# Position of the first pair's query projection in the prologue ring sequence, across the tensor, scalar and vector engines

A Trainium2 kernel in raw Bass, reviewed for correctness before it was run.

## The reference

~~~python
import numpy as np
import jax
import jax.numpy as jnp
def _softmax(x, axis=-1):
    return jax.nn.softmax(x, axis=axis)
def _gelu(x):
    return jax.nn.gelu(x, approximate=True)
def _silu(x):
    return jax.nn.silu(x)
def _sigmoid(x):
    return jax.nn.sigmoid(x)
def _layernorm(x, axis=-1, eps=1e-05):
    m = jnp.mean(x, axis=axis, keepdims=True)
    v = jnp.var(x, axis=axis, keepdims=True)
    return (x - m) / jnp.sqrt(v + eps)
def _scatter_add(tgt, idx, src, axis=0):
    return tgt.at[idx].add(src)
def _segment_sum(src, seg, n):
    return jax.ops.segment_sum(src, seg, n)
kernel_name = 'mk_prb_d1_jaxref_r8_f9694c'
def setup_inputs(seed: int=0):
    np.random.seed(seed)
    _w = jnp.asarray
    def _L0_attn_setup():
        import jax, jax.numpy as jnp
        import numpy as np
        B, S, DIM, H, DH = (1, 1024, 256, 32, 64)
        W = 128
        CBS = 64
        NMEM = 4
        SCALE = DH ** (-0.5)
        def rms_norm(x, w):
            eps = jnp.finfo(x.dtype).eps
            return x * jax.lax.rsqrt(jnp.mean(x * x, axis=-1, keepdims=True) + eps) * w
        def local_attention(q, k, v):
            b, h, n, d = q.shape
            nb = n // W
            qb = q.reshape(b, h, nb, W, d)
            kb = k.reshape(b, h, nb, W, d)
            vb = v.reshape(b, h, nb, W, d)
            prev = lambda t: jnp.concatenate([jnp.zeros_like(t[:, :, :1]), t[:, :, :-1]], axis=2)
            kk = jnp.concatenate([prev(kb), kb], axis=3)
            vv = jnp.concatenate([prev(vb), vb], axis=3)
            sim = jnp.einsum('bhnid,bhnjd->bhnij', qb, kk) * SCALE
            qi = jnp.arange(nb)[:, None] * W + jnp.arange(W)[None, :]
            kj = (jnp.arange(nb)[:, None] - 1) * W + jnp.arange(2 * W)[None, :]
            dist = qi[:, :, None] - kj[:, None, :]
            allowed = (dist >= 0) & (dist <= W) & (kj[:, None, :] >= 0)
            sim = jnp.where(allowed[None, None], sim, -jnp.finfo(sim.dtype).max)
            attn = jax.nn.softmax(sim, axis=-1)
            out = jnp.einsum('bhnij,bhnjd->bhnid', attn, vv)
            return out.reshape(b, h, n, d)
        key = jax.random.key(seed)
        ks = jax.random.split(key, 12)
        di = H * DH
        f = lambda k, shape: jax.random.normal(k, shape, jnp.float32) * 0.02
        return dict(inp=jax.random.normal(ks[0], (B, S, DIM), jnp.float32), rms_w=jnp.ones((DIM,), jnp.float32), w_qkv=f(ks[1], (DIM, 3 * di)), k_pos=f(ks[2], (H, CBS, DH)), v_pos=f(ks[3], (H, CBS, DH)), kc_w=f(ks[4], (H, DH, DH, CBS)), kc_b=f(ks[5], (H, DH)), vc_w=f(ks[6], (H, DH, DH, CBS)), vc_b=f(ks[7], (H, DH)), mem_kv=f(ks[8], (2, H, NMEM, DH)), w_comb=f(ks[9], (DIM, 3 * H)), b_comb=jnp.zeros((3 * H,), jnp.float32), w_out=f(ks[10], (di, DIM)))
    _L0_attn_in = _L0_attn_setup()
    def _L0_ffn_setup():
        import jax, jax.numpy as jnp
        import numpy as np
        EPS = 1e-08
        def _bit_quant(w):
            scale = jnp.maximum(jnp.mean(jnp.abs(w)), EPS)
            w_ternary = jnp.clip(jnp.round(w / scale), -1.0, 1.0)
            return w + jax.lax.stop_gradient(w_ternary - w)
        key = jax.random.key(seed)
        k = jax.random.split(key, 5)
        emb, dff = (256, 1024)
        B, S = (4, 256)
        x = jax.random.normal(k[0], (B, S, emb), dtype=jnp.float32)
        w1 = jax.random.normal(k[1], (dff, emb), dtype=jnp.float32) * 0.02
        b1 = jax.random.normal(k[2], (dff,), dtype=jnp.float32) * 0.02
        w2 = jax.random.normal(k[3], (emb, dff), dtype=jnp.float32) * 0.02
        b2 = jax.random.normal(k[4], (emb,), dtype=jnp.float32) * 0.02
        return {'x': x, 'w1': w1, 'b1': b1, 'w2': w2, 'b2': b2}
    _L0_ffn_in = _L0_ffn_setup()
    _d = {'L0_attn_inp': _L0_attn_in['inp'], 'L0_attn_rms_w': _L0_attn_in['rms_w'], 'L0_attn_w_qkv': _L0_attn_in['w_qkv'], 'L0_attn_k_pos': _L0_attn_in['k_pos'], 'L0_attn_v_pos': _L0_attn_in['v_pos'], 'L0_attn_kc_w': _L0_attn_in['kc_w'], 'L0_attn_kc_b': _L0_attn_in['kc_b'], 'L0_attn_vc_w': _L0_attn_in['vc_w'], 'L0_attn_vc_b': _L0_attn_in['vc_b'], 'L0_attn_mem_kv': _L0_attn_in['mem_kv'], 'L0_attn_w_comb': _L0_attn_in['w_comb'], 'L0_attn_b_comb': _L0_attn_in['b_comb'], 'L0_attn_w_out': _L0_attn_in['w_out'], 'L0_ffn_w1': _L0_ffn_in['w1'], 'L0_ffn_b1': _L0_ffn_in['b1'], 'L0_ffn_w2': _L0_ffn_in['w2'], 'L0_ffn_b2': _L0_ffn_in['b2']}
    _x0 = _d['L0_attn_inp']
    _d['L0_attn_inp'] = jax.random.normal(jax.random.fold_in(jax.random.key(seed), 1), (1, 1024, 256), dtype=_x0.dtype)
    del _x0
    return _d
def reference(L0_attn_inp, L0_attn_rms_w, L0_attn_w_qkv, L0_attn_k_pos, L0_attn_v_pos, L0_attn_kc_w, L0_attn_kc_b, L0_attn_vc_w, L0_attn_vc_b, L0_attn_mem_kv, L0_attn_w_comb, L0_attn_b_comb, L0_attn_w_out, L0_ffn_w1, L0_ffn_b1, L0_ffn_w2, L0_ffn_b2):
    def _L0_attn_ref(inp, rms_w, w_qkv, k_pos, v_pos, kc_w, kc_b, vc_w, vc_b, mem_kv, w_comb, b_comb, w_out):
        import jax, jax.numpy as jnp
        import numpy as np
        B, S, DIM, H, DH = (1, 1024, 256, 32, 64)
        W = 128
        CBS = 64
        NMEM = 4
        SCALE = DH ** (-0.5)
        def rms_norm(x, w):
            eps = jnp.finfo(x.dtype).eps
            return x * jax.lax.rsqrt(jnp.mean(x * x, axis=-1, keepdims=True) + eps) * w
        def local_attention(q, k, v):
            b, h, n, d = q.shape
            nb = n // W
            qb = q.reshape(b, h, nb, W, d)
            kb = k.reshape(b, h, nb, W, d)
            vb = v.reshape(b, h, nb, W, d)
            prev = lambda t: jnp.concatenate([jnp.zeros_like(t[:, :, :1]), t[:, :, :-1]], axis=2)
            kk = jnp.concatenate([prev(kb), kb], axis=3)
            vv = jnp.concatenate([prev(vb), vb], axis=3)
            sim = jnp.einsum('bhnid,bhnjd->bhnij', qb, kk) * SCALE
            qi = jnp.arange(nb)[:, None] * W + jnp.arange(W)[None, :]
            kj = (jnp.arange(nb)[:, None] - 1) * W + jnp.arange(2 * W)[None, :]
            dist = qi[:, :, None] - kj[:, None, :]
            allowed = (dist >= 0) & (dist <= W) & (kj[:, None, :] >= 0)
            sim = jnp.where(allowed[None, None], sim, -jnp.finfo(sim.dtype).max)
            attn = jax.nn.softmax(sim, axis=-1)
            out = jnp.einsum('bhnij,bhnjd->bhnid', attn, vv)
            return out.reshape(b, h, n, d)
        b, n, _ = inp.shape
        x = rms_norm(inp, rms_w)
        q, k, v = jnp.split(x @ w_qkv, 3, axis=-1)
        split = lambda t: t.reshape(b, n, H, DH).transpose(0, 2, 1, 3)
        q, k, v = (split(q), split(k), split(v))
        nc = n // CBS
        kb = (k + jnp.tile(k_pos, (1, nc, 1))).reshape(b, H, nc, CBS, DH)
        vb = (v + jnp.tile(v_pos, (1, nc, 1))).reshape(b, H, nc, CBS, DH)
        ck = jnp.einsum('bhnti,hoit->bhno', kb, kc_w) + kc_b[None, :, None, :]
        cv = jnp.einsum('bhnti,hoit->bhno', vb, vc_w) + vc_b[None, :, None, :]
        ck = jnp.concatenate([jnp.broadcast_to(mem_kv[0], (b, H, NMEM, DH)), ck], axis=2)
        cv = jnp.concatenate([jnp.broadcast_to(mem_kv[1], (b, H, NMEM, DH)), cv], axis=2)
        csim = jnp.einsum('bhid,bhjd->bhij', q, ck) * SCALE
        cq_seq = jnp.arange(n)
        ck_seq = (jnp.arange(nc) + 1) * CBS - 1
        ck_seq = jnp.concatenate([jnp.full((NMEM,), -1, ck_seq.dtype), ck_seq])
        cmask = ck_seq[None, :] < cq_seq[:, None]
        csim = jnp.where(cmask[None, None], -jnp.finfo(csim.dtype).max, csim)
        cattn = jax.nn.softmax(csim, axis=-1)
        comp = jnp.einsum('bhij,bhjd->bhid', cattn, cv)
        local = local_attention(q, k, v)
        cw = jax.nn.sigmoid(x @ w_comb + b_comb).reshape(b, n, H, 3).transpose(0, 2, 1, 3)
        out = (cw[..., 0:1] + cw[..., 1:2]) * local + cw[..., 2:3] * comp
        out = out.transpose(0, 2, 1, 3).reshape(b, n, H * DH)
        return out @ w_out
    def _L0_ffn_ref(x, w1, b1, w2, b2):
        import jax, jax.numpy as jnp
        import numpy as np
        EPS = 1e-08
        def _bit_quant(w):
            scale = jnp.maximum(jnp.mean(jnp.abs(w)), EPS)
            w_ternary = jnp.clip(jnp.round(w / scale), -1.0, 1.0)
            return w + jax.lax.stop_gradient(w_ternary - w)
        w1q = _bit_quant(w1)
        w2q = _bit_quant(w2)
        h = jnp.einsum('bsd,fd->bsf', x, w1q) + b1
        h = jax.nn.gelu(h, approximate=False)
        return jnp.einsum('bsf,df->bsd', h, w2q) + b2
    x = L0_attn_inp
    xn = _layernorm(x, axis=-1)
    x = x + _L0_attn_ref(xn, L0_attn_rms_w, L0_attn_w_qkv, L0_attn_k_pos, L0_attn_v_pos, L0_attn_kc_w, L0_attn_kc_b, L0_attn_vc_w, L0_attn_vc_b, L0_attn_mem_kv, L0_attn_w_comb, L0_attn_b_comb, L0_attn_w_out) + _L0_ffn_ref(xn, L0_ffn_w1, L0_ffn_b1, L0_ffn_w2, L0_ffn_b2)
    return x
_drawn_inputs = setup_inputs
def setup_inputs(seed=0):
    import zlib
    import numpy as np
    out = dict(_drawn_inputs(seed))
    spreads = {'L0_attn_rms_w': (1.0, 0.6), 'L0_attn_b_comb': (0.0, 0.8)}
    factors = {'L0_attn_w_qkv': 8.0,
     'L0_attn_k_pos': 200.0,
     'L0_attn_v_pos': 8.0,
     'L0_attn_kc_w': 8.0,
     'L0_attn_kc_b': 200.0,
     'L0_attn_vc_w': 8.0,
     'L0_attn_vc_b': 200.0,
     'L0_attn_w_comb': 8.0,
     'L0_attn_w_out': 8.0,
     'L0_ffn_b1': 50.427,
     'L0_ffn_b2': 200.0}
    for name, (base, spread) in spreads.items():
        noise = np.random.default_rng([zlib.crc32(name.encode()), seed]).standard_normal(out[name].shape)
        drawn = base * np.exp(spread * noise) if base else spread * noise
        out[name] = jnp.asarray(drawn.astype(out[name].dtype))
    for name, factor in factors.items():
        out[name] = (out[name] * factor).astype(out[name].dtype)
    return out
~~~

## The kernel before

This version passed the check below.

Parts that the change does not touch are left out, as marked.

~~~python
from contextlib import ExitStack
import concourse.bass as bass
from concourse import mybir
F32 = mybir.dt.float32
F32R = mybir.dt.float32r
ALU = mybir.AluOpType
ACT = mybir.ActivationFunctionType
AX = mybir.AxisListType
P = 128
S, DIM, H, DH = 1024, 256, 32, 64
W = 128
CBS = 64
NB = S // CBS
T = S // P
KT = DIM // P
NP = H // 2
DFF = 1024
FT = DFF // P
SCALE = DH ** -0.5
NEG = -1e30
LN_EPS, RMS_EPS, Q_EPS = 1e-5, 1.1920929e-07, 1e-8
WARM = 18
ROUND = 1.5 * 2 ** 23
PRO_ITEMS = ([f"{n}{j}" for n in ("xr", "pos") for j in range(4)] + ["k0", "k1", "v0", "v1"]
             + [f"xn{j}" for j in range(4)] + ["q0", "q1", "t0", "t1", "g0", "g1"]
             + [f"{n}{j}" for n in ("w1", "w2") for j in range(4)])
FFN_ITEMS = [f"h{g}_{f}" for g in range(2) for f in range(FT)]
FFN_OUT = [f"f{g}_{j}" for g in range(2) for j in range(2)]
ORDER = PRO_ITEMS + [x for g in range(2) for x in FFN_ITEMS[g * FT:(g + 1) * FT] + FFN_OUT[g * 2:g * 2 + 2]]
RING0 = len(ORDER)
PAIR_ITEMS = ["k0", "k1", "v0", "v1", "q0", "q1", "c0", "c1", "t0", "t1"]
RING_PER_PAIR = len(PAIR_ITEMS)
assert RING0 % 2 == 0 and all(int(x[-1]) % 2 == n % 2 for n, x in enumerate(ORDER))
def layer(nc, inp, rms_w, w_qkv, k_pos, v_pos, kc_w, kc_b, vc_w, vc_b, w_comb, b_comb, w_out,
          w1, b1, w2, b2, out):
    with ExitStack() as ctx:
        def sb(name, shape, dtype=F32, at=ctx):
            return at.enter_context(nc.sbuf_tensor(name, shape, dtype))
        def sem(name):
            return ctx.enter_context(nc.semaphore(name))
        acc = sb("acc", [P, T, DIM])
        xr_h = sb("xr_h", [P, KT, S], F32R)
        xr_l = sb("xr_l", [P, KT, S], F32R)
        pw_h = sb("pw_h", [P, KT, 3, P], F32R)
        pw_l = sb("pw_l", [P, KT, 3, P], F32R)
        pos_T = sb("pos_T", [P, NP, 2, CBS])
        with ExitStack() as early:
            raw = sb("raw", [P, 8192], at=early)
        with ExitStack() as early:
            g_h = sb("g_h", [P, FT, 512], F32R, at=early)
            g_l = sb("g_l", [P, FT, 512], F32R, at=early)
        conv_w = [sb(f"conv_w{s}", [P, 2, DH, CBS]) for s in (1, 0)][::-1]
        proj_w = [sb(f"proj_w{s}", [P, KT, 3, P]) for s in range(2)]
        out_w = [sb(f"out_w{s}", [P, DIM]) for s in range(2)]
        conv_b = [sb(f"conv_b{s}", [P, P]) for s in range(2)]
        with ExitStack() as early:
            xn_h = sb("xn_h", [P, KT, S], F32R, at=early)
            xn_l = sb("xn_l", [P, KT, S], F32R, at=early)
        kqv1 = sb("kqv1", [P, 4, S])
        kz = [[sb(f"kz{s}{h}", [P, S]) for h in range(2)] for s in range(1)]
        kz.append([kqv1[:, 0], kqv1[:, 1]])
        q_T = [sb("q_T0", [P, S]), kqv1[:, 2]]
        v_T = sb("v_T", [P, S])
        v_tok = [sb("v_tok0", [P, T, P]), kqv1[:, 3].rearrange("p (t n) -> p t n", t=T)]
        kvb = sb("kvb", [P, CBS, 64])
        s_neg = sb("s_neg", [P, 2, 2, 2 * W])
        with ExitStack() as early:
            xr_xn = sb("xr_xn", [P, T, DIM], at=early)
            xr_T = sb("xr_T", [P, KT, S], at=early)
        with ExitStack() as early:
            w1_T = sb("w1_T", [P, KT, DFF], F32R, at=early)
            w2_T = sb("w2_T", [P, FT, DIM], F32R, at=early)
        prob = sb("prob", [P, 4, 2, 2 * W])
        turned_o = sb("turned_o", [P, 2, 2, 4 * P])
# ... lines 75 to 103 left out
        rms_c = sb("rms_c", [P, KT])
        b1_c = sb("b1_c", [P, FT])
        b2_r = sb("b2_r", [P, DIM])
        bc_r = sb("bc_r", [P, 3 * H])
# ... lines 108 to 112 left out
        xr = xc = xr_xn
        w1_s = raw[:, 0:2048].rearrange("p (j c) -> p j c", j=FT)
        w2_s = raw[:, 2048:4096].rearrange("p (j f) -> p j f", j=2)
        pos_raw = raw[:, 4096:6144].rearrange("p (h d) -> p h d", h=H)
# ... lines 117 to 120 left out
        bank = [ctx.enter_context(nc.psum_tensor(f"bank{n}", [P, 512], F32)) for n in range(8)]
# ... lines 122 to 154 left out
        FREE_SIM, FREE_EXP, FREE_PT, FREE_PV, FREE_Y, FREE_BANK = 2, 4, 4, 2, 3, 1
        def wait_filled(eng, k):
            eng.wait_ge(filled[k % 2], k // 2 + 1)
        def pro(name):
            return ORDER.index(name)
        class Pair:
            def __init__(self, i, s):
# ... lines 162 to 172 left out
        def _(sp):
# ... lines 174 to 207 left out
            load_outw(1, 1)
            sp.wait_ge(filled[1], pro("f1_1") // 2 + 1)
            load_conv(1, 1)
            def pair(i, s):
# ... lines 212 to 228 left out
        def _(pool):
# ... lines 230 to 290 left out
            def build(q, slot, kv):
                for h in range(2):
# ... lines 293 to 297 left out
                    pool.wait_ge(bd_ready, q * 4 + (2 * kv + h + 1))
            pool.wait_ge(emptied[0], pro("v0") // 2 + 1)
            pool.wait_ge(emptied[1], pro("pos3") // 2 + 1)
            build(0, 0, 0)
            build(0, 0, 1)
# ... lines 303 to 307 left out
            pool.wait_ge(b2_added, 4)
            pool.wait_ge(filled[1], pro("q1") // 2 + 1)
            split_weights(1, 0, 1)
            for b in range(2):
                pool.wait_ge(filled[b], pro(f"h1_{FT - 2 + b}") // 2 + 1)
            link(pool.memset(kz[1][0][64:128], 0.0))
            link(pool.memset(kz[1][1][0:64], 0.0))
            pool.sem_inc(consts, 1)
            def pair(i, s, prep, split):
# ... lines 317 to 329 left out
                for b in range(1, T):
                    scale(b)
                    if split and b == 2:
                        pool.wait_ge(filled[1], pr.ordinal("q1"))
                    if split and b in (2, 3):
                        split_high(s, i + 1, b - 2)
# ... lines 336 to 343 left out
        def _(pe):
            cnt = [0]
            def item_pro(name, fn):
                k = pro(name)
                if k >= 2:
                    pe.wait_ge(emptied[k % 2], k // 2)
                fn(ring[k % 2]).then_inc(filled[k % 2], 1)
            def tr4(blocks, idn=None):
# ... lines 352 to 356 left out
                return f
            def project(j, half):
                def f(ps):
                    parts = [(w, x, kt) for kt in range(KT) for w, x in ((pw_h, xr_h), (pw_l, xr_h), (pw_h, xr_l))]
                    for n, (w, x, kt) in enumerate(parts):
                        last = pe.matmul(ps[:], w[:, kt, j, :], x[:, kt, half * 512:half * 512 + 512],
                                         start=(n == 0), stop=(n == len(parts) - 1))
                    return last
                return f
            def v_back(half):
                return tr4([v_T[:, (4 * half + j) * P:(4 * half + j + 1) * P] for j in range(4)])
            def conv(slot, t0, t1):
                for t in range(t0, t1):
                    g = 64 * (t % 2)
                    last = pe.matmul(p_conv[g:g + 64, 0:128], kvb[:, t, :],
                                     conv_w[slot][:, :, :, t].rearrange("p a o -> p (a o)"),
                                     start=(t < 2), stop=(t >= CBS - 2), skip_group_check=True)
                return last
            pe.wait_ge(consts, 2)
            for _ in range(WARM):
                pe.matmul(p_y[:, 0:P], ident[:], ident[:], start=True, stop=True)
            for kt in range(KT):
                for half in range(2):
                    if kt == 0:
                        pe.wait_ge(xr_ready, 4 * half + 4)
                    item_pro(f"xr{2 * kt + half}", tr4([xr[:, 4 * half + j, kt * P:kt * P + P] for j in range(4)]))
            pe.wait_ge(pos_in, 32)
            for m in range(4):
                item_pro(f"pos{m}", tr4([pos_raw[:, 8 * m + 2 * j:8 * m + 2 * j + 2, :].rearrange("p h d -> p (h d)") for j in range(4)]))
            pe.wait_ge(x_split, 4)
            pe.wait_ge(w_split, 4)
            for half in range(2):
                item_pro(f"k{half}", project(1, half))
            for half in range(2):
                item_pro(f"v{half}", project(2, half))
            pe.wait_ge(wsum, 2)
            pe.matmul(p_y[:, 0:2], ones[:], wstat[:, 0:2], start=True, stop=True).then_inc(wtot, 1)
            pe.wait_ge(xn_ready, T)
            for kt in range(KT):
                for half in range(2):
                    item_pro(f"xn{2 * kt + half}", tr4([xc[:, 4 * half + j, kt * P:kt * P + P] for j in range(4)]))
            for half in range(2):
                item_pro(f"q{half}", project(0, half))
            for half in range(2):
                item_pro(f"t{half}", v_back(half))
            pe.wait_ge(small_in, 64)
            for g in range(2):
                def f(ps, g=g):
                    for j in range(4):
                        for kt in range(KT):
                            last = pe.matmul(ps[:, j * 96:(j + 1) * 96], xr_T[:, kt, (4 * g + j) * P:(4 * g + j + 1) * P],
                                             wcomb[:, kt], start=(kt == 0), stop=(kt == KT - 1))
                    return last
                item_pro(f"g{g}", f)
            pe.wait_ge(wq_ready, 1)
            for kt in range(KT):
                for half in range(2):
                    item_pro(f"w1{2 * kt + half}", tr4([w1_s[:, 4 * half + j, kt * P:kt * P + P] for j in range(4)]))
            pe.wait_ge(wq_ready, 2)
            for m in range(4):
                item_pro(f"w2{m}", tr4([w2_s[:, e, (2 * m + f) * P:(2 * m + f + 1) * P] for f in range(2) for e in range(2)]))
            for g in range(2):
                for b in range(2):
                    pe.wait_ge(emptied[b], pro(f"w2{2 + b}") // 2 + 1)
                for ft in range(FT):
                    def f(ps, g=g, ft=ft):
                        for kt in range(KT):
                            for x in (xn_h, xn_l):
                                last = pe.matmul(ps[:], w1_T[:, kt, ft * P:(ft + 1) * P], x[:, kt, g * 512:g * 512 + 512],
                                                 start=(kt == 0 and x is xn_h), stop=(kt == KT - 1 and x is xn_l))
                        return last
                    item_pro(f"h{g}_{ft}", f)
                for j in range(2):
                    def f(ps, g=g, j=j):
                        for m in range(2):
                            for ft in range(FT):
                                if j == m == 0:
                                    pe.wait_ge(g_split, FT * g + ft + 1)
                                for x in (g_h, g_l):
                                    last = pe.matmul(ps[:, m * DIM:(m + 1) * DIM], x[:, ft, (2 * j + m) * P:(2 * j + m + 1) * P],
                                                     w2_T[:, ft], start=(ft == 0 and x is g_h), stop=(ft == FT - 1 and x is g_l))
                        return last
                    item_pro(f"f{g}_{j}", f)
            pe.wait_ge(bd_ready, 4)
            pe.wait_ge(bd2_ready, 4)
            pe.wait_ge(conv_in[0], 64)
            conv(0, 0, CBS).then_inc(conv_done, 1)
            def sim(p, s, b):
                if b == 1:
                    pe.wait_ge(y_added, p * 4 + FREE_BANK)
                pe.wait_ge(sim_read, p * T + (b + 1))
                lo = (b - 1) * W if b else 0
                for h in range(2):
                    last = pe.matmul(p_sim[b % 2][:, h * 256 + (0 if b else W):(h + 1) * 256], q_T[s][:, b * P:(b + 1) * P],
                                     kz[s][h][:, lo:(b + 1) * W], start=True, stop=True)
                last.then_inc(sim_done, 1)
            def pair(i, s, prep):
                pr = Pair(i, s)
                p, nx = pr.p, pr.nxt
                def item(name, fn):
                    b = int(name[1])
                    ring_wait_free(pe, b, pr.ordinal(name) if prep else pr.ordinal_last(name))
                    fn(ring[b]).then_inc(filled[b], 1)
                def turn_probs(b):
                    pe.wait_ge(p_ready, p * T + (b + 1))
                    pe.wait_ge(pt_evac, p * T + (b + FREE_BANK))
                    for h in range(2):
                        for c in range(0 if b else 1, 2):
                            last = pe.transpose(p_pt[:, (2 * h + c) * P:(2 * h + c + 1) * P],
                                                prob[:, b % 4, h, c * W:(c + 1) * W], ident[:])
                    last.then_inc(pt_done, 1)
                def pv(b):
                    pe.wait_ge(pt_evac, p * T + (b + 1 + FREE_BANK))
                    for c in range(0 if b else 1, 2):
                        for h in range(2):
                            last = pe.matmul(p_o[64 * h:64 * h + 64, (b % 4) * P:(b % 4 + 1) * P],
                                             v_tok[s][:, b - 1 + c, 64 * h:64 * h + 64], prob_T[:, b % 2, 2 * h + c, :],
                                             start=False, stop=True, skip_group_check=True)
                    last.then_inc(pv_done, 1)
                def comp_out(half):
                    pe.wait_ge(emptied[half], pr.ordinal(f"c{half}") if prep else pr.ordinal_last(f"c{half}"))
                    pe.wait_ge(o_evac, p * 2 + (half + FREE_BANK))
                    pe.matmul(p_o[:], cv_bd[:], pc_T[:, half * 512:half * 512 + 512], start=True, stop=False,
                              skip_group_check=True)
                def y(j):
# ... lines 482 to 501 left out
                if prep:
                    pe.wait_ge(w_split, p * 4 + 8)
                    item("k0", project(1, 0))
                    item("k1", project(1, 1))
                pe.wait_ge(ckcv, p + 1)
                pe.wait_ge(pt_evac, p * T + FREE_BANK)
# ... lines 508 to 516 left out
                if prep:
                    item("v0", project(2, 0))
                    item("v1", project(2, 1))
                if prep:
                    item("q0", project(0, 0))
                    item("q1", project(0, 1))
                turn_probs(0)
                pe.wait_ge(pc_ready, p + 1)
                for half in range(2):
                    def f(ps, half=half):
                        for j in range(4):
                            last = pe.transpose(ps[0:96, j * P:(j + 1) * P],
                                                c_p[:, 4 * half + j].rearrange("p a n -> p (a n)").bitcast(F32), ident[:])
                        return last
                    item(f"c{half}", f)
                sim(p, s, 2)
                comp_out(0)
                for b in range(T):
                    if b:
                        turn_probs(b)
                        if b + 2 < T:
                            sim(p, s, b + 2)
                    if prep:
                        if b == 0:
                            for half in range(2):
                                pe.wait_ge(emptied[half], pr.ordinal(f"v{half}"))
                                item(f"t{half}", v_back(half))
                        else:
                            if b == 1:
                                pe.wait_ge(bd_ready, p * 4 + 8)
                                pe.wait_ge(bd2_ready, p * 4 + 8)
                                pe.wait_ge(conv_in[nx], (pr.nxt_use + 1) * 64)
                                pe.wait_ge(csim_read, p + 1)
                            conv(nx, 8 * (b - 1), 8 * b)
                    if b == 4:
                        comp_out(1)
                    pv(b)
                    if b in (5, 6):
                        y(b - 5)
                if prep:
                    conv(nx, 56, CBS).then_inc(conv_done, 1)
                    sim(p + 1, nx, 0)
                y(2)
                y(3)
            pe.wait_ge(consts, 5)
            sim(0, 0, 0)
            with pe.Fori(0, NP // 2 - 1) as i:
                pair(i, 0, True)
                pair(i, 1, True)
            pair(NP // 2 - 1, 0, True)
            pair(NP // 2 - 1, 1, False)
        @block.scalar
        def _(act):
            def item_pro(name):
                k = pro(name)
                assert k % 2 == 0
                act.wait_ge(filled[0], k // 2 + 1)
                return ring[0]
            def take(name, slot, ps, ins_wait=None):
                if name == "k0":
                    act.copy(kz[slot][0][0:64, 0:512], ps[0:64, :])
                    return act.copy(kz[slot][1][64:128, 0:512], ps[64:128, :])
                if name == "v0":
                    return act.copy(v_T[:, 0:512], ps[:])
                if name == "q0":
                    return act.mul(q_T[slot][:, 0:512], ps[:], SCALE)
                if name == "t0":
                    return act.copy(v_tok[slot][:, 0:4].rearrange("p b n -> p (b n)"), ps[:])
                return act.copy(pc_T[0:96, 0:512], ps[0:96, :])
            def load_table(func):
                act.activation(unused[:, 0:1], unused[:, 1:2], func)
            act.wait_ge(consts, 1)
            load_table(ACT.Sqrt)
            for r in range(2):
                act.wait_ge(rt_in, r + 1)
                act.activation(stat[:, 4 + r], stat[:, 2 + r], ACT.Sqrt).then_inc(rt_out, 1)
            act.wait_ge(rms_in, 16)
            for kt in range(KT):
                ps = item_pro(f"xr{2 * kt}")
                act.activation(xr_T[:, kt, 0:512], ps[:], ACT.Copy, scale=rms_c[:, kt:kt + 1]).then_inc(xr_T_ready, 1)
                act.activation(xr_h[:, kt, 0:512], ps[:], ACT.Copy, scale=rms_c[:, kt:kt + 1]).then_inc(emptied[0], 1)
            for m in range(4):
                wait_filled(act, pro(f"pos{m}"))
                act.copy(pos_T[:, 4 * m:4 * m + 4].rearrange("p a b c -> p (a b c)"), ring[m % 2][:]).then_inc(emptied[m % 2], 1)
            def abs_sums(n, w_s):
                act.wait_ge(w12_in, 32)
                for half in range(2):
                    part = w_s[:, 4 * half:4 * half + 4] if n == 0 else w_s[:, half:half + 1]
                    if n + half:
                        act.wait_ge(wabs, 2 * n + half)
                    act.activation(w_abs.rearrange("p (a b) -> p a b", a=part.shape[1]), part, ACT.Abs,
                                   accum_out=wstat[:, 4 + 2 * n + half:5 + 2 * n + half]).then_inc(wabs, 1)
            act.wait_ge(consts, 3)
            abs_sums(0, w1_s)
            take("k0", 0, item_pro("k0")).then_inc(emptied[0], 1)
            abs_sums(1, w2_s)
            take("v0", 0, item_pro("v0")).then_inc(emptied[0], 1)
            for kt in range(KT):
                for half in range(2):
                    wait_filled(act, pro(f"xn{2 * kt + half}"))
                    act.copy(xn_h[:, kt, 512 * half:512 * half + 512], ring[half][:]).then_inc(xn_h_ready, 1)
            for name in ("q0", "t0"):
                take(name, 0, item_pro(name)).then_inc(emptied[0], 1)
            ps = item_pro("g0")
            act.copy(sig[:, 0:4].rearrange("p b n -> p (b n)"), ps[:, 0:384]).then_inc(emptied[0], 1)
            load_table(ACT.Gelu)
            for kt in range(KT):
                act.activation(w1_T[:, kt, 0:512], item_pro(f"w1{2 * kt}")[:], ACT.Copy, bias=-ROUND).then_inc(emptied[0], 1)
            for m in (0, 2):
                act.activation(w2_T[:, 2 * m:2 * m + 2].rearrange("p f e -> p (f e)"), item_pro(f"w2{m}")[:],
                               ACT.Copy, bias=-ROUND).then_inc(emptied[0], 1)
            act.wait_ge(small_in, 64)
            act.wait_ge(bd_ready, 4)
            for g in range(2):
                for ft in range(FT):
                    k = pro(f"h{g}_{ft}")
                    n = FT * g + ft
                    wait_filled(act, k)
                    if n >= 4:
                        act.wait_ge(g_split, n - 3)
                    act.activation(g_f[ft % 4], ring[k % 2][:], ACT.Gelu, bias=b1_c[:, ft:ft + 1]).then_inc(emptied[k % 2], 1)
                    if ft % 2 == 0:
                        act.wait_ge(emptied[0], k // 2 + 1)
                        act.copy(g_h[:, ft], g_f[ft % 4]).then_inc(gh_ready, 1)
            act.wait_ge(glog, 1)
            act.activation(sig[:], sig[:], ACT.Exp, scale=-1.0).then_inc(gexp, 1)
            def exps(p, b):
                lo = 0 if b else W
                act.wait_ge(sim_read, p * T + (b + 1 + FREE_SIM))
                act.wait_ge(pt_done, p * T + (b + 1))
                for h in range(2):
                    act.activation(prob[:, b % 4, h, lo:], s_neg[:, b % 2, h, lo:], ACT.Exp, bias=ncol[:, b, h:h + 1],
                                   scale=-1.0, accum_out=lsum[:, b, h:h + 1]).then_inc(exp_done, 1)
            def pair(i, s, prep):
                pr = Pair(i, s)
                p = pr.p
                def evac(name):
                    act.wait_ge(filled[0], pr.ordinal(name) if prep else pr.ordinal_last(name))
                    take(name, s if name == "c0" else pr.nxt, ring[0]).then_inc(emptied[0], 1)
                def second_half(name):
                    act.wait_ge(filled[1], pr.ordinal(name))
                    if name == "k1":
                        act.wait_ge(bd2_ready, p * 4 + 6)
                        act.copy(kz[pr.nxt][0][0:64, 512:1024], ring[1][0:64, :])
                        last = act.copy(kz[pr.nxt][1][64:128, 512:1024], ring[1][64:128, :])
                    elif name == "v1":
                        last = act.copy(v_T[:, 512:1024], ring[1][:])
                    else:
                        last = act.mul(q_T[pr.nxt][:, 512:1024], ring[1][:], SCALE)
                    last.then_inc(emptied[1], 1)
                if prep:
                    evac("k0")
                act.wait_ge(csT_done, p + 1)
                act.copy(cs_T[:], p_pt[:, 0:256]).then_inc(csT_evac, 1)
                if prep:
                    second_half("k1")
                if prep:
                    evac("v0")
                act.wait_ge(cs_ready, p + 1)
                act.activation(c_e[:], c_s[:], ACT.Exp).then_inc(ce_ready, 1)
                if prep:
                    second_half("v1")
                exps(p, 1)
                if prep:
                    evac("q0")
                    second_half("q1")
                evac("c0")
                for b in range(T):
# ... lines 685 to 691 left out
                    if b == 0 and prep:
                        evac("t0")
                if prep:
                    exps(p + 1, 0)
# ... lines 696 to 704 left out
        def _(dve):
            n = [0]
            def link(ins):
                n[0] += 1
                ins.then_inc(dch, 1)
                dve.wait_ge(dch, n[0])
            def item_pro(name):
                k = pro(name)
                dve.wait_ge(filled[k % 2], k // 2 + 1)
                return ring[k % 2]
# ... lines 715 to 736 left out
            def evac_pro(name, dst, kt=None):
                ps = item_pro(name)
                if kt is None:
                    dve.tensor_copy(dst, ps[:]).then_inc(emptied[1], 1)
                else:
                    dve.tensor_scalar(dst, ps[:], rms_c[:, kt:kt + 1], None, ALU.mult).then_inc(emptied[1], 1)
            def take(name, slot, ps):
                if name == "k1":
                    dve.tensor_copy(kz[slot][0][0:64, 512:1024], ps[0:64, :])
                    return dve.tensor_copy(kz[slot][1][64:128, 512:1024], ps[64:128, :])
                if name == "v1":
                    return dve.tensor_copy(v_T[:, 512:1024], ps[:])
                if name == "q1":
                    return dve.tensor_scalar(q_T[slot][:, 512:1024], ps[:], SCALE, None, ALU.mult)
                if name == "t1":
                    return dve.tensor_copy(v_tok[slot][:, 4:8].rearrange("p b n -> p (b n)"), ps[:])
                return dve.tensor_copy(pc_T[0:96, 512:1024], ps[0:96, :])
# ... lines 754 to 761 left out
            for kt in range(KT):
                ps = item_pro(f"xr{2 * kt + 1}")
                dve.tensor_scalar(xr_T[:, kt, 512:1024], ps[:], rms_c[:, kt:kt + 1], None, ALU.mult).then_inc(xr_T_ready, 1)
                dve.tensor_scalar(xr_h[:, kt, 512:1024], ps[:], rms_c[:, kt:kt + 1], None, ALU.mult).then_inc(emptied[1], 1)
            dve.wait_ge(xr_T_ready, 4)
            for b in range(2):
                dve.wait_ge(emptied[b], pro(f"xr{2 + b}") // 2 + 1)
            for half in range(2):
                for kt in range(KT):
                    c = slice(512 * half, 512 * half + 512)
                    dve.tensor_tensor(out=xr_l[:, kt, c], in0=xr_T[:, kt, c], in1=xr_h[:, kt, c], op=ALU.subtract).then_inc(x_split, 1)
            for b in range(T):
                dve.tensor_scalar(xc[:, b], acc[:, b], mv[:, b, 0:1], stat[:, 6, b:b + 1], ALU.subtract, ALU.mult).then_inc(xn_ready, 1)
            dve.wait_ge(consts, 3)
            for half in range(2):
                dve.wait_ge(emptied[half], pro(f"pos{2 + half}") // 2 + 1)
            def prep0(name):
                ps = item_pro(name)
                if name in ("k1", "v1"):
                    build(0, int(name == "v1"), ps)
                take(name, 0, ps).then_inc(emptied[1], 1)
            prep0("k1")
            dve.wait_ge(wabs, 4)
            for j in range(2):
                dve.tensor_tensor(out=wstat[:, j:j + 1], in0=wstat[:, 4 + 2 * j:5 + 2 * j], in1=wstat[:, 5 + 2 * j:6 + 2 * j],
                                  op=ALU.add).then_inc(wsum, 1)
            prep0("v1")
            dve.wait_ge(wtot, 1)
            link(dve.tensor_scalar(wstat[:, 2:4], p_y[:, 0:2], 1.0 / (DFF * DIM), Q_EPS, ALU.mult, ALU.max))
            dve.reciprocal(wstat[:, 8:10], wstat[:, 2:4]).then_inc(wscale, 1)
            for kt in range(KT):
                for half in range(2):
                    ps = item_pro(f"xn{2 * kt + half}")
                    c = slice(512 * half, 512 * half + 512)
                    dve.wait_ge(xn_h_ready, 2 * kt + half + 1)
                    dve.tensor_tensor(out=xn_l[:, kt, c], in0=ps[:], in1=xn_h[:, kt, c], op=ALU.subtract).then_inc(emptied[half], 1)
            def ternary(n_w, w_s):
                dve.wait_ge(wscale, 1)
                link(dve.tensor_scalar(w_s, w_s, wstat[:, 8 + n_w:9 + n_w], 1.0, ALU.mult, ALU.min))
                dve.tensor_scalar(w_s, w_s, -1.0, ROUND, ALU.max, ALU.add).then_inc(wq_ready, 1)
            ternary(0, w1_s)
            prep0("q1")
            prep0("t1")
            ternary(1, w2_s)
            dve.wait_ge(small_in, 64)
            ps = item_pro("g1")
            dve.tensor_copy(sig[:, 4:8].rearrange("p b n -> p (b n)"), ps[:, 0:384]).then_inc(emptied[1], 1)
            for b in range(2):
                dve.wait_ge(emptied[b], pro(f"g{b}") // 2 + 1)
            dve.tensor_tensor(out=sig[:], in0=sig[:], in1=bc_r[:].unsqueeze(1).broadcast_to([P, T, 3 * H]), op=ALU.add).then_inc(glog, 1)
            for kt in range(KT):
                ps = item_pro(f"w1{2 * kt + 1}")
                dve.tensor_scalar(w1_T[:, kt, 512:1024], ps[:], -ROUND, None, ALU.add).then_inc(emptied[1], 1)
            for m in (1, 3):
                ps = item_pro(f"w2{m}")
                dve.tensor_scalar(w2_T[:, 2 * m:2 * m + 2].rearrange("p f e -> p (f e)"), ps[:], -ROUND, None, ALU.add).then_inc(emptied[1], 1)
            dve.wait_ge(b2_added, 4)
            for g in range(2):
                for ft in range(FT):
                    n_h = FT * g + ft
                    dve.wait_ge(emptied[ft % 2], pro(f"h{g}_{ft}") // 2 + 1)
                    if ft % 2:
                        link(dve.tensor_copy(g_h[:, ft], g_f[ft % 4]))
                    else:
                        dve.wait_ge(gh_ready, n_h // 2 + 1)
                    dve.tensor_tensor(out=g_l[:, ft], in0=g_f[ft % 4], in1=g_h[:, ft], op=ALU.subtract).then_inc(g_split, 1)
                for j in range(2):
                    ps = item_pro(f"f{g}_{j}")
                    a = acc[:, 4 * g + 2 * j:4 * g + 2 * j + 2].rearrange("p b c -> p (b c)")
                    dve.tensor_tensor(out=a, in0=a, in1=ps[:], op=ALU.add).then_inc(emptied[pro(f"f{g}_{j}") % 2], 1)
            def conv_out(q, slot, use):
                dve.wait_ge(conv_done, q + 1)
                dve.wait_ge(bias_in[slot], (use + 1) * 64)
                dve.tensor_tensor(out=conv_s[:], in0=p_conv[:, 0:128], in1=conv_b[slot][:], op=ALU.add).then_inc(conv_evac, 1)
            dve.wait_ge(gexp, 1)
            link(dve.tensor_scalar(sig[:], sig[:], 1.0, None, ALU.add))
            link(dve.reciprocal(sig[:], sig[:]))
            sg = sig[:].rearrange("p b (q h k) -> p q b h k", h=2, k=3)
            dve.tensor_tensor(out=gate[:, :, 0], in0=sg[:, :, :, :, 0], in1=sg[:, :, :, :, 1], op=ALU.add).then_inc(gates, 1)
            dve.tensor_copy(gate[:, :, 1], sg[:, :, :, :, 2]).then_inc(gates, 1)
            conv_out(0, 0, 0)
            dve.wait_ge(gates, 2)
            CCHAIN, LCHAIN = 9, 8
            def scores(p, b):
                c0 = 0 if b else 1
                dve.wait_ge(sim_done, p * T + (b + 1))
                dve.wait_ge(exp_done, (p * T + b) * 2 + 2)
                dve.sem_inc(step_begun, 1)
                for h in range(2):
                    ins = dve.tensor_tensor_reduce(
                        out=s_neg[:, b % 2, h, c0 * W:].rearrange("p (c j) -> p c j", j=W),
                        in0=p_sim[b % 2][:, h * 256 + c0 * W:(h + 1) * 256].rearrange("p (c j) -> p c j", j=W),
                        in1=mask_l[:, c0:], scale=-1.0, scalar=-NEG * 2, op0=ALU.add, op1=ALU.min,
                        accum_out=ncol[:, b, h:h + 1])
                ins.then_inc(sim_read, 1)
            def pair(i, s, prep):
                pr = Pair(i, s)
                p = pr.p
                c, l = [0], [0]
                def link_c(ins):
                    c[0] += 1
                    ins.then_inc(cchain, 1)
                    dve.wait_ge(cchain, p * CCHAIN + c[0])
                def build_half(name):
                    if name == "k1":
                        dve.wait_ge(filled[1], pr.ordinal(name))
                        build(p + 1, 0, ring[1])
                    else:
                        dve.wait_ge(emptied[1], pr.ordinal(name))
                        build(p + 1, 1, v_T[:, 512:1024])
                def evac(name):
                    dve.wait_ge(filled[1], pr.ordinal(name) if prep else pr.ordinal_last(name))
                    take(name, s if name == "c1" else pr.nxt, ring[1]).then_inc(emptied[1], 1)
                def row_scale(b):
                    l[0] += 1
                    dve.wait_ge(exp_done, (p * T + b) * 2 + (2 + FREE_EXP))
# ... lines 878 to 920 left out
                for b in range(T):
# ... lines 922 to 926 left out
                    if b == 0 and prep:
                        evac("t1")
                    if b in (6, 7):
                        y_add(b - 6)
# ... lines 931 to 944 left out
_INS = ["L0_attn_inp", "L0_attn_rms_w", "L0_attn_w_qkv", "L0_attn_k_pos", "L0_attn_v_pos", "L0_attn_kc_w",
        "L0_attn_kc_b", "L0_attn_vc_w", "L0_attn_vc_b", "L0_attn_w_comb", "L0_attn_b_comb", "L0_attn_w_out",
        "L0_ffn_w1", "L0_ffn_b1", "L0_ffn_w2", "L0_ffn_b2"]
def kernel(**inputs):
# ... lines 949 to 954 left out
    for name in _INS:
        a = _np.ascontiguousarray(inputs[name])
        arrays[f"in_{name}_dram"] = a
        args.append(nc.dram_tensor(f"in_{name}_dram", a.shape, _mybir.dt.from_np(a.dtype), kind="ExternalInput").ap())
    args.append(nc.dram_tensor("out_0_dram", (1, S, DIM), F32, kind="ExternalOutput").ap())
# ... lines 960 to 963 left out
~~~

## The change

The query projection for pair 0 is not needed until the first local-attention scores, so the change takes ring items `q0` and `q1` out of the path that leads to the gates, the ternary weights and the FFN. They are issued after the last FFN output instead. The scalar and vector engines evacuate the two items at the matching later points. The tensor engine gets an explicit wait before the first `sim`, because no later ring item now implies that `q_T[0]` is written.

~~~diff
--- before.py
+++ after.py
@@ -21,13 +21,13 @@
 LN_EPS, RMS_EPS, Q_EPS = 1e-5, 1.1920929e-07, 1e-8
 WARM = 18
 ROUND = 1.5 * 2 ** 23
 PRO_ITEMS = ([f"{n}{j}" for n in ("xr", "pos") for j in range(4)] + ["k0", "k1", "v0", "v1"]
-             + [f"xn{j}" for j in range(4)] + ["q0", "q1", "t0", "t1", "g0", "g1"]
+             + [f"xn{j}" for j in range(4)] + ["t0", "t1", "g0", "g1"]
              + [f"{n}{j}" for n in ("w1", "w2") for j in range(4)])
 FFN_ITEMS = [f"h{g}_{f}" for g in range(2) for f in range(FT)]
 FFN_OUT = [f"f{g}_{j}" for g in range(2) for j in range(2)]
-ORDER = PRO_ITEMS + [x for g in range(2) for x in FFN_ITEMS[g * FT:(g + 1) * FT] + FFN_OUT[g * 2:g * 2 + 2]]
+ORDER = PRO_ITEMS + [x for g in range(2) for x in FFN_ITEMS[g * FT:(g + 1) * FT] + FFN_OUT[g * 2:g * 2 + 2]] + ["q0", "q1"]
 RING0 = len(ORDER)
 PAIR_ITEMS = ["k0", "k1", "v0", "v1", "q0", "q1", "c0", "c1", "t0", "t1"]
 RING_PER_PAIR = len(PAIR_ITEMS)
 assert RING0 % 2 == 0 and all(int(x[-1]) % 2 == n % 2 for n, x in enumerate(ORDER))
@@ -395,10 +395,8 @@
             for kt in range(KT):
                 for half in range(2):
                     item_pro(f"xn{2 * kt + half}", tr4([xc[:, 4 * half + j, kt * P:kt * P + P] for j in range(4)]))
             for half in range(2):
-                item_pro(f"q{half}", project(0, half))
-            for half in range(2):
                 item_pro(f"t{half}", v_back(half))
             pe.wait_ge(small_in, 64)
             for g in range(2):
                 def f(ps, g=g):
@@ -436,8 +434,10 @@
                                     last = pe.matmul(ps[:, m * DIM:(m + 1) * DIM], x[:, ft, (2 * j + m) * P:(2 * j + m + 1) * P],
                                                      w2_T[:, ft], start=(ft == 0 and x is g_h), stop=(ft == FT - 1 and x is g_l))
                         return last
                     item_pro(f"f{g}_{j}", f)
+            for half in range(2):
+                item_pro(f"q{half}", project(0, half))
             pe.wait_ge(bd_ready, 4)
             pe.wait_ge(bd2_ready, 4)
             pe.wait_ge(conv_in[0], 64)
             conv(0, 0, CBS).then_inc(conv_done, 1)
@@ -558,8 +558,10 @@
                     sim(p + 1, nx, 0)
                 y(2)
                 y(3)
             pe.wait_ge(consts, 5)
+            for b in range(2):
+                pe.wait_ge(emptied[b], pro(f"q{b}") // 2 + 1)
             sim(0, 0, 0)
             with pe.Fori(0, NP // 2 - 1) as i:
                 pair(i, 0, True)
                 pair(i, 1, True)
@@ -614,10 +616,9 @@
             for kt in range(KT):
                 for half in range(2):
                     wait_filled(act, pro(f"xn{2 * kt + half}"))
                     act.copy(xn_h[:, kt, 512 * half:512 * half + 512], ring[half][:]).then_inc(xn_h_ready, 1)
-            for name in ("q0", "t0"):
-                take(name, 0, item_pro(name)).then_inc(emptied[0], 1)
+            take("t0", 0, item_pro("t0")).then_inc(emptied[0], 1)
             ps = item_pro("g0")
             act.copy(sig[:, 0:4].rearrange("p b n -> p (b n)"), ps[:, 0:384]).then_inc(emptied[0], 1)
             load_table(ACT.Gelu)
             for kt in range(KT):
@@ -637,8 +638,9 @@
                     act.activation(g_f[ft % 4], ring[k % 2][:], ACT.Gelu, bias=b1_c[:, ft:ft + 1]).then_inc(emptied[k % 2], 1)
                     if ft % 2 == 0:
                         act.wait_ge(emptied[0], k // 2 + 1)
                         act.copy(g_h[:, ft], g_f[ft % 4]).then_inc(gh_ready, 1)
+            take("q0", 0, item_pro("q0")).then_inc(emptied[0], 1)
             act.wait_ge(glog, 1)
             act.activation(sig[:], sig[:], ACT.Exp, scale=-1.0).then_inc(gexp, 1)
             def exps(p, b):
                 lo = 0 if b else W
@@ -799,9 +801,8 @@
                 dve.wait_ge(wscale, 1)
                 link(dve.tensor_scalar(w_s, w_s, wstat[:, 8 + n_w:9 + n_w], 1.0, ALU.mult, ALU.min))
                 dve.tensor_scalar(w_s, w_s, -1.0, ROUND, ALU.max, ALU.add).then_inc(wq_ready, 1)
             ternary(0, w1_s)
-            prep0("q1")
             prep0("t1")
             ternary(1, w2_s)
             dve.wait_ge(small_in, 64)
             ps = item_pro("g1")
@@ -832,8 +833,9 @@
             def conv_out(q, slot, use):
                 dve.wait_ge(conv_done, q + 1)
                 dve.wait_ge(bias_in[slot], (use + 1) * 64)
                 dve.tensor_tensor(out=conv_s[:], in0=p_conv[:, 0:128], in1=conv_b[slot][:], op=ALU.add).then_inc(conv_evac, 1)
+            prep0("q1")
             dve.wait_ge(gexp, 1)
             link(dve.tensor_scalar(sig[:], sig[:], 1.0, None, ALU.add))
             link(dve.reciprocal(sig[:], sig[:]))
             sg = sig[:].rearrange("p b (q h k) -> p q b h k", h=2, k=3)
~~~

## The check

The check is the build for the chip, then a run in the instruction-level simulator with its race detector on. The run must end, and the outputs must be finite and agree with the reference within bounds. The ways it can end:

A. it passes
B. a data race: two accesses to the same memory (SBUF, PSUM or DRAM) that nothing orders, a PSUM bank conflict among them
C. a semaphore race: a wait that different increments can meet, or an increment or clear that is not ordered with a wait and can change what the wait sees
D. deadlock or hang: instructions wait on each other for ever, whether the build finds the cycle, the simulator stops, or the run times out
E. NaN or inf turns up in an output or on the way
F. wrong values: finite, but they differ from the reference by more than the check allows
G. a read of memory that was never written or still holds another tile's data, or an access out of bounds
H. the build refuses the kernel: no space, an operand or instruction that the hardware rules do not allow, or a check of the builder such as low-precision accumulation
I. the chip stops the program with an error

## The review, before the run

**Ring order and parity.** The new ORDER is xr 0–3, pos 4–7, k/v 8–11, xn 12–15, t 16–17, g 18–19, w1 20–23, w2 24–27, h0 28–35, f0 36–37, h1 38–45, f1 46–47, q 48–49. RING0 stays 50, so the pair loop's ordinals do not move. Every name still matches its parity, so the assert holds. The visible prologue ring waits take their values from `pro(name)` and shift with the list.

**Program order against ORDER.** The tensor engine issues t, g, w1, w2, FFN, then q. The scalar engine takes t0, g0, w1, w2, the h items, then q0. The vector engine takes t1, g1, w1, w2, the FFN items, then q1. All three agree with the list.

**Counts.**
- `emptied[0]` gets xr 2, pos 2, k0/v0 2, xn 2, t0/g0 2, w1 2, w2 2, h0 4, f0 1, h1 4, f1 1, q0 1, which is 25.
- `emptied[1]` is the mirror image, also 25.
- The first `k0` of pair 0 needs 25, which is met.
- Both engines increment these semaphores, but item k is filled only after `emptied >= k // 2`. The 25th increment can therefore only be q's, and no other increment can satisfy the wait.

**v_T into t0/t1, now two items earlier.** `t0` (16) waits for `emptied[0] >= 8`, which covers v0 (10). `t1` (17) waits for `emptied[1] >= 8`, which covers v1 (11). The bank's previous item, xn2 or xn3, is covered too. The vector engine empties it only after `xn_h_ready`, so the scalar engine's read of the bank is also finished.

**Weights read by the late projection.** This place deserves the least trust, because `pw_h` and `pw_l` must hold pair 0's q columns through the whole FFN. The only visible prologue overwrite is `split_weights(1, 0, 1)`. It sits behind `pool.wait_ge(filled[1], pro("q1") // 2 + 1)`, now 25, and q0 precedes q1 on the tensor queue. `xr_h` and `xr_l` are allocated for the whole kernel and are needed by every pair.

**q_T[0].** It lies after `kqv1`, outside the reused xn, raw and xr/w1/w2 regions. The scalar engine writes columns 0:512 and the vector engine 512:1024. The first visible reader is `sim(0, 0, 0)`, behind the new `pe.wait_ge(emptied[b], pro(f"q{b}") // 2 + 1)`, 25 on both rings. Without that wait `sim` could read early, because `consts >= 5` does not cover the evacuations.

**Deadlock.**
- q0 waits for `emptied[0] >= 24` (f1_0) and q1 for `emptied[1] >= 24` (f1_1), both from the vector engine before its `prep0("q1")`.
- The scalar engine's q0 needs only `filled[0] >= 25`. It then reaches Exp, whose `glog` was signalled before the FFN, and `gexp` releases the vector engine.
- GpSimd waits for q1 only after its builds and `b2_added`, so `bd_ready` and `b2_added`, which the FFN needs, are already out.
- Its fifth `consts` increment, after the `kz[1]` memsets, now follows q1. The tensor engine issues q1 before it waits for `consts >= 5`.
- On the tensor queue `w_split >= 8` is first needed inside pair 0. No cycle exists.

**Other reuse.** `load_conv(1, 1)` waits for f1_1 (`filled[1] >= 24`), the last matmul that reads `g_h` and `g_l`; the late q items do not touch that region. The `kz[1]` memsets still wait for the last h1 matmuls before reusing xn memory. `w2_T` replaces `xr_T` only after the g matmuls, whose order against w2 is unchanged.

**PSUM.** q0 and q1 use the two ring banks, each behind the previous item's empty. Each is one 512-column fp32 group with start on its first matmul only. `conv` and `sim` use other banks.

**Numerics.** Operands, split terms and SCALE are unchanged. The `act.mul` after Gelu is a plain scale, and Exp is issued after it as before.

**Residual doubt.** Some SP and GpSimd prologue lines are not shown. A wait on q1 there, ahead of a load the FFN needs, would hang. The visible waits make that unlikely.

Chances: A 0.93, B 0.02, C 0.01, D 0.02, E 0.003, F 0.01, G 0.004, H 0.002, I 0.001.

Forecast: A.

## The result

The version passed the check.

## An earlier try

An earlier version of this change failed with a data race:

~~~text
RaceCondition: Single-core race (core 0)
READ(q_T0) without proper synchronization with prior op WRITE(q_T0) which is Activation instruction #54, but this READ is only synchronized with Activation instructions through #53.
Prior Instruction I-2344 : ACT Activation wait:S[ring_filled0]>=25 out=[dt.float32@q_T0_set:[[1024, 128], [1, 512]]] in=[dt.float32@bank0_set:[[512, 128], [1, 512]], 0, 0.125, 0] func=ActivationFunctionType.Identity  update:S[ring_emptied0]++1
Current Instruction I-1103 :  PE Matmult wait:S[sim_read]>=1 out=[dt.float32@bank3_set+128:[[512, 128], [1, 128]]] in=[dt.float32@kz00_set:[[1024, 128], [1, 128]], dt.float32@q_T0_set:[[1024, 128], [1, 128]]] start_tensor_calc=True stop_tensor_calc=True tile_size=(128, 128) tile_position=(0, 0) 
~~~

From that version to this one:

~~~diff
--- before.py
+++ after.py
@@ -553,18 +553,20 @@
                     pv(b)
                     if b in (5, 6):
                         y(b - 5)
                 if prep:
                     conv(nx, 56, CBS).then_inc(conv_done, 1)
                     sim(p + 1, nx, 0)
                 y(2)
                 y(3)
             pe.wait_ge(consts, 5)
+            for b in range(2):
+                pe.wait_ge(emptied[b], pro(f"q{b}") // 2 + 1)
             sim(0, 0, 0)
             with pe.Fori(0, NP // 2 - 1) as i:
                 pair(i, 0, True)
                 pair(i, 1, True)
             pair(NP // 2 - 1, 0, True)
             pair(NP // 2 - 1, 1, False)
         @block.scalar
         def _(act):
             def item_pro(name):
~~~

## Which parts matter

Each of these was run through the same check:

- the change without its part at lines 25 to 25 (from `+ [f"xn{j}" for j in range(4)] + ["q0", "q1", "t0", "t1", "g0", "g1"]`) of the kernel before: deadlocked ("DeadlockException: Deadlock detected! / simulate(): machine quiescent with 32 timeline(s) still parked — deadlock: /   core 0 I-2271: parked on SemWait { wait: SyncWait { sync_type: semaphore, id: 132, ant_name: Some("ring_filled0"), wait_mode: sem_ge_imm, wait_value: Some(10), wait_reg: None }, receive_overhead_ns: 8 }")
- the change without its part at lines 562 to 619 (from `sim(0, 0, 0)`) of the kernel before: deadlocked ("DeadlockException: Deadlock detected! / simulate(): machine quiescent with 50 timeline(s) still parked — deadlock: /   core 0 I-2269: parked on SemWait { wait: SyncWait { sync_type: semaphore, id: 132, ant_name: Some("ring_filled0"), wait_mode: sem_ge_imm, wait_value: Some(25), wait_reg: None }, receive_overhead_ns: 8 }")
- the change without its part at lines 641 to 641 (from `act.wait_ge(glog, 1)`) of the kernel before: deadlocked ("DeadlockException: Deadlock detected! / simulate(): machine quiescent with 6 timeline(s) still parked — deadlock: /   core 0 I-1104: parked on SemWait { wait: SyncWait { sync_type: semaphore, id: 134, ant_name: Some("ring_emptied0"), wait_mode: sem_ge_imm, wait_value: Some(25), wait_reg: None }, receive_overhead_ns: 12 }")

## Why

**What changed in the ring.** `q0` and `q1` move from positions 16 and 17 of `ORDER` to 48 and 49, and `RING0` stays 50. The prologue ring waits shown get their value from `pro(name)`, so they follow the list. Each engine must then take the items in the same order as the list.

Counting the releases of bank 0 gives two each for xr, pos, k0/v0, xn, t0/g0, w1 and w2. Ten more come from the FFN and one from `q0`, which makes 25.

**The list and the engines must move together.** Two runs show this.

- With line 25 of the kernel before kept, `ORDER` holds `q0` twice and `pro("t0")` is 18. The tensor engine reaches `t0` and needs `emptied[0] >= 9` when only eight releases exist. The ninth would be the scalar engine's release of `t0`, behind its wait for `filled[0] >= 10`. That is the printed parked wait, and both stop.
- With the part at lines 562 to 619 left out, the scalar engine meets `q0` before `t0` and parks on `filled[0] >= 25`, the printed value. The tensor engine has issued `t0` and needs `emptied[0] >= 9` for `g0`. That release sits behind the scalar engine's parked wait.

**The late evacuation is needed.** Without `take("q0", 0, item_pro("q0"))`, the run parks on `ring_emptied0` at 25. In code order the tensor engine first issues `q0` and `q1`, then reaches the wait before `sim(0, 0, 0)`. In the code shown, the next release of bank 0 by the scalar engine is in `pair()`. It is fed by items that the tensor engine issues only after that wait.

**`q_T[0]` before the first scores.** At its old place `q0` had ring value 9, and `t0` at 18 waited for `emptied[0] >= 9`. So the tensor engine learned of the evacuation without a wait of its own. At the end of the list no prologue item follows on bank 0.

The earlier try had no wait there and failed. The scalar write of `q_T0` columns 0:512 was instruction #54, and the matmul was ordered only through #53. The two waits `pe.wait_ge(emptied[b], pro(f"q{b}") // 2 + 1)` close this with 25 on each bank. `filled[1]`, on which GpSimd waits before the visible `consts` increment, says only that the projection is in PSUM.

**Operands kept alive through the FFN.** `project` reads `xr_h`, `xr_l`, `pw_h` and `pw_l`, which are allocated on the outer context. Had it read `xr_T`, the moved item would have read memory that `w2_T` reuses (not run). The visible rewrite of weights, `split_weights(1, 0, 1)`, is behind `filled[1] >= pro("q1") // 2 + 1`. That value moved from 9 to 25 with the list; a fixed 9 would no longer have waited for `q1` (not run).

**No new cycle.** On the tensor queue the q items precede `pe.wait_ge(consts, 5)`. GpSimd waits for `q1` before its visible `consts` increment. If that is the fifth, issuing q after the wait would hang (not run).

**Not settled.** No run leaves out only the `emptied[1]` wait. The race report stops at the scalar half, and later ring items may already cover columns 512:1024, which `sim` first reads at `b == 4`. The moved `prep0("q1")` and the moved tensor-engine items were not left out one by one. `split_weights` and `ring_wait_free` are in lines left out.

## On a chip

The pass says nothing about time saved on a chip. `q0` now runs between Gelu and Exp on the scalar engine. By the ScalarE page of the Trainium skill, a function missing from the active table set gives wrong results without a fault, and the compiler back end normally prevents this by placing table loads; no run shown tests that.

## The review in hindsight

The forecast was right. The deciding step was the `q_T[0]` paragraph, which found the new wait at 25 on both rings and said "Without that wait `sim` could read early, because `consts >= 5` does not cover the evacuations." The earlier try failed in exactly that way.

The count of 25 per bank and the comparison of each engine's order with `ORDER` also held. The runs with parts left out parked on 10 and 25, values that this arithmetic gives.

One ranking was off. The review gave the least trust to `pw_h` and `pw_l`, whose visible guard moves by itself with `pro("q1")`. The delicate place was the `q_T[0]` read, which had lost the cover that `t0` used to give and needed a new line.

## What to carry to other kernels

When an item moves to the end of a ring, look for readers of its result that were ordered only because a later ring item waited for the same release. The earlier try raced because that implied wait was gone. When waits are computed from a position in a list, check that the list and the program order of every engine move together, since the runs with one of them left behind deadlocked. A semaphore that says an item is filled does not say that its evacuation is done.
